# A change to a kernel

A Trainium2 kernel in raw Bass. Each change is traced through the code before it is run; then its result is given, and at the end why.

## The inputs

The reference program's inputs, by name, type and shape:

~~~text
x: float32 [1250, 1024]
src: int32 [21250]
dst: int32 [21250]
edge_type_8: int32 [21250]
L0_gnn_weight: float32 [8, 1024, 1024]
L0_gnn_root: float32 [1024, 1024]
L0_gnn_bias: float32 [1024]
L0_gnn_w_gate: float32 [2048, 1024]
L0_gnn_b_gate: float32 [1024]
L0_ffn_gate_w: float32 [8, 1024]
L0_ffn_w1: float32 [8, 1024, 256]
L0_ffn_w2: float32 [8, 256, 1024]
L0_ffn_w3: float32 [8, 1024, 256]
~~~

## The kernel

This version passes the check below. Parts that the changes do not touch are left out, as marked.

~~~python
import numpy as np
import concourse.bass as bass
from concourse import mybir
from contextlib import ExitStack
F32 = mybir.dt.float32
F32R = mybir.dt.float32r
BF16 = mybir.dt.bfloat16
I32 = mybir.dt.int32
U32 = mybir.dt.uint32
ALU = mybir.AluOpType
ACT = mybir.ActivationFunctionType
AX = mybir.AxisListType
P = 128
# ... lines 14 to 16 left out
def shapes(x, src, weight, w1, gate_w):
# ... lines 18 to 20 left out
    s["R"] = weight.shape[0]
    s["X"], _, s["H"] = w1.shape
    s["NT"] = -(-s["N"] // P)
    s["NP"] = s["NT"] * P
    s["KC"] = s["D"] // P
# ... lines 26 to 35 left out
def build_program(nc, x, src, dst, edge_type, weight, root, bias, w_gate, b_gate,
                  gate_w, w1, w2, w3, out):
    s = shapes(x, src, weight, w1, gate_w)
    N, D, R, X, H, NT, NP, KC, HC = (s[k] for k in ("N", "D", "R", "X", "H", "NT", "NP", "KC", "HC"))
    E, EFULL, EREST, ECOLS, ET, MT, MTE = (
        s[k] for k in ("E", "EFULL", "EREST", "ECOLS", "ET", "MT", "MTE"))
    LASTP = N - (NT - 1) * P
    HALF = D // 2
    assert ET % 4 == 0 and ECOLS >= EFULL + (EREST > 0) and HALF == BANK and D == 1024 and R == 8 and X == 8
    KEYS = NP * R
    BT = NT * R
    with ExitStack() as ctx:
        banks = ctx.enter_context(nc.psum_tensor("banks", [P, 8 * BANK], F32))
        psum = [banks[:, i * BANK:(i + 1) * BANK] for i in range(8)]
        def sem(name):
            return ctx.enter_context(nc.semaphore(name))
        size = {F32: 4, F32R: 4, BF16: 2, I32: 4, U32: 4}
        class Zone:
            def __init__(self, start, length):
                self.at, self.end, self.start = start, start + length, start
            def put(self, name, shape, dt):
                n = size[dt] * int(np.prod(shape[1:]))
                n = -(-n // 32) * 32
                assert self.at + n <= self.end, (name, self.at + n - self.end)
                t = nc.alloc_sbuf_tensor_at(name, shape, dt, offset=self.at)
                self.at += n
                return t
        KB = 1024
# ... lines 64 to 66 left out
        OFF_T = base + 185 * 32
        OFF_STAGE = OFF_T + 80 * KB
        OFF_YOUT = OFF_STAGE + 8 * KB
        OFF_W0 = OFF_YOUT + 8 * KB
        OFF_W1 = OFF_W0 + 32 * KB
        OFF_END = OFF_W1 + 32 * KB
# ... lines 73 to 79 left out
        tile_block = keep.put("tile_block", [P, ET], I32)
        tri = keep.put("tri", [P, P], BF16)
        ones = keep.put("ones", [P, P], BF16)
        acc = nc.alloc_sbuf_tensor_at("acc", [P, NT * D], F32, offset=OFF_END)
# ... lines 84 to 90 stand in the diff
        YX = dram("YX", (2, NP, D))
        INV = dram("INV", (KEYS, 1))
        SORTED = dram("SORTED", (P * (ET + 1), 3), I32)
        XN2 = dram("XN2", (NP, D))
# ... lines 95 to 99 left out
            def step(ins):
                count[0] += 1
                ins.then_inc(done, 1)
                eng.wait_ge(done, count[0])
            return step
        xhi = nc.alloc_sbuf_tensor_at("xhi", [P, KC, NP], F32R, offset=OFF_T)
        xlo = nc.alloc_sbuf_tensor_at("xlo", [P, KC, NP], F32R, offset=OFF_T + 4 * KC * NP)
# ... lines 107 to 114 left out
        before = z2t.put("before", [P, NT, ECOLS], F32)
# ... lines 116 to 130 left out
        x_first = nc.alloc_sbuf_tensor_at("x_first", [P, XA, D], F32, offset=OFF_W1)
# ... lines 132 to 138 left out
        xin = [sem(f"x_loaded{j}") for j in range(NT)]
# ... lines 140 to 148 left out
        stage = nc.alloc_sbuf_tensor_at("w_stage", [P, 2, 2, HALF], F32, offset=OFF_STAGE)
        w_early = nc.alloc_sbuf_tensor_at("w_early", [P, 2, 2, HALF], F32, offset=OFF_YOUT)
        yout = nc.alloc_sbuf_tensor_at("y_out", [P, 4, HALF], F32, offset=OFF_YOUT)
        whi = [nc.alloc_sbuf_tensor_at(f"whi{h}", [P, KC, HALF], F32R, offset=o)
               for h, o in enumerate((OFF_W0, OFF_W1))]
        wlo = [nc.alloc_sbuf_tensor_at(f"wlo{h}", [P, KC, HALF], F32R, offset=o + 16 * KB)
               for h, o in enumerate((OFF_W0, OFF_W1))]
        z2b = Zone(z2.at, LIMIT - z2.at)
        CPQ, SORT_R = 7, 2
        SG1 = ECOLS // (SORT_R * CPQ)
        assert SORT_R * SG1 * CPQ == ECOLS and SG1 % 2 == 0
# ... lines 160 to 166 stand in the diff
        z1 = Zone(OFF_END, LIMIT - OFF_END)
        s2hi = z1.put("s2hi", [P, KH, HN], F32R)
        s2lo = z1.put("s2lo", [P, KH, HN], F32R)
        s4hi = z1.put("s4hi", [P, KH, HN], F32R)
        s4lo = z1.put("s4lo", [P, KH, HN], F32R)
        half_v = [nc.alloc_sbuf_tensor_at(f"half_v{i}", [P, HALF], F32, offset=OFF_YOUT + 2 * KB * i) for i in range(4)]
        half_v.append(z1.put("half_v4", [P, HALF], F32))
        def summed_at(name, t):
# ... lines 175 to 181 stand in the diff
        half_u = [z1w.put(f"half_u{i}", [P, HALF], F32) for i in range(TR)]
        half_y = [z1w.put("half_y0", [P, HALF], F32),
                  nc.alloc_sbuf_tensor_at("half_y1", [P, HALF], F32, offset=OFF_STAGE + 6 * KB)]
        raw_n = 3
        raw = nc.alloc_sbuf_tensor_at("raw_chunk", [P, raw_n, HALF], F32, offset=OFF_STAGE)
        ring_hi = [nc.alloc_sbuf_tensor_at(f"ring_hi{i}", [P, KH, HALF], F32R, offset=OFF_W0 + 16 * KB * i)
                   for i in range(2)]
        ring_lo = [nc.alloc_sbuf_tensor_at(f"ring_lo{i}", [P, KH, HALF], F32R, offset=OFF_W0 + 16 * KB * i + 8 * KB)
                   for i in range(2)]
        whi3 = nc.alloc_sbuf_tensor_at("whi3", [P, KC, HALF], F32R, offset=OFF_W0)
# ... lines 192 to 198 stand in the diff
        CHAIN_A, ALONE, CHAIN_B, CHAIN_C = (0, 1, 2, 3, 4), (5, 6, 7, 0, 1), (2, 3, 4, 5, 6), (7, 0, 1, 2, 3)
        PRODUCT_BANKS = (CHAIN_A, CHAIN_A, ALONE, CHAIN_B, CHAIN_B, CHAIN_C, CHAIN_C)
        FIRST_HALF = R0 * 2 * NT
        def right(n, k):
            r, p = R0 + n // 7, n % 7
            w = TW[(r - R0) * D:(r - R0 + 1) * D, :] if p in (2, 3, 5, 6) else weight[r]
            low, wide = p in (1, 4, 5, 6), p in (3, 4, 5)
# ... lines 206 to 213 stand in the diff
        T_STEPS = 8 * (R - R0)
        t_stored = [16 + 64 * len(range(i, T_STEPS, TS)) for i in range(TS)]
        t_made, x21_moved = sem("t_weights_made"), sem("x21_moved")
        q_hi, q_lo, tile_done = sem("ring_hi_written"), sem("ring_lo_written"), sem("product_tiles_done")
        copied, summed = sem("product_tiles_copied"), sem("product_tiles_summed")
        s_raw, s_hi, s_ready = sem("x_sums_raw"), sem("x_sums_hi"), sem("x_sums_ready")
        OUTS = 48
        hy_out = [sem(f"half_y_stored{i}") for i in range(2)]
        YB, COUNT_BANK = 4, psum[7]
# ... lines 223 to 230 left out
        w_hi, w_lo = sem("w_hi_written"), sem("w_lo_written")
        y_ready, y_evac = sem("y_ready"), sem("y_evacuated")
        y_out = [sem(f"y_stored{i}") for i in range(YB)]
        cols_ready, cols_used, places_ready = (
            sem("onehots_ready"), sem("onehots_used"), sem("edge_places_ready"))
        acc_set, inv_ready, bias_in = (
            sem("acc_set"), sem("inv_ready"), sem("bias_loaded"))
        RANK_AFTER = ((0, NT - 1), (1, 3))
        FIRST_SPLITS, FIRST_LOADS = (3, 5, 7, 8), (4, 6, 8, 9)
        def w_rows(w, q, h):
            return w[2 * q * P:(2 * q + 2) * P, h * HALF:(h + 1) * HALF].rearrange("(k p) n -> p k n", p=P)
        z3 = Zone(OFF_W1 + 16 * KB, 16 * KB)
        after_acc = OFF_END + 4 * NT * D
        GR, HR, SR, SG = 6, 3, 4, 2
        gath_at = [OFF_W0 + 16 * KB + 4 * D * i for i in range(4)] + [z3.start, OFF_YOUT + 4 * KB]
        gath = [nc.alloc_sbuf_tensor_at(f"gathered{i}", [P, D], F32, offset=o) for i, o in enumerate(gath_at)]
        glo = [nc.alloc_sbuf_tensor_at(f"glo{i}", [P, D], F32R, offset=o) for i, o in enumerate(gath_at)]
# ... lines 248 to 250 left out
        LAG_SPLIT, LAG_OUT, LEAD = 3, 4, 2 * KC
# ... lines 252 to 255 left out
        g_in, G0 = pool_moved, [16 * n for n in pool_moves]
        assert GR == len(pool_moved)
        sel_ready, g_hi, g_lo, g_used, acc_done = (
            sem("sel_ready"), sem("rows_hi"), sem("rows_lo"), sem("edge_tiles_used"), sem("pairs_accumulated"))
        def steps():
            a, b = [(NT - 2, k) for k in range(KC)], [(NT - 1, k) for k in range(KC)]
            order = [(j, k) for j in range(NT - 2) for k in range(KC)] + a[:3]
            for k in range(3, KC):
                order += [b[k - 3], a[k]]
            order += b[KC - 3:]
            half, t, later = NT * KC, 0, {}
            for c in range(4 * half):
# ... lines 268 to 274 left out
                if k == KC - 1:
# ... lines 276 to 279 left out
        wghi = nc.alloc_sbuf_tensor_at("wghi", [P, KC, D], F32R, offset=OFF_T)
        wglo = nc.alloc_sbuf_tensor_at("wglo", [P, KC, D], F32R, offset=OFF_T + 32 * KB)
        za, zb, zc = (Zone(OFF_T + 64 * KB, 16 * KB), Zone(OFF_YOUT, OFF_W1 - OFF_YOUT),
# ... lines 283 to 286 left out
        zb.at += 8 * KB
# ... lines 288 to 406 left out
        def shift_logits(v, step, a, b):
            logits = LOGITS[:, a * X:b * X].rearrange("p (j e) -> p j e", e=X)
            step(v.tensor_reduce(red[:, 0, a:b], logits, AX.X, ALU.max))
            v.tensor_tensor(lg[:, a:b], logits, red[:, 0, a:b].unsqueeze(2).to_broadcast([P, b - a, X]),
                            ALU.subtract).then_inc(rt_lg, 1)
# ... lines 412 to 427 left out
        with nc.Block() as block:
            @block.sync
            def _(sp):
# ... lines 431 to 442 left out
                def load_x(*tiles):
                    for j in tiles:
                        if j == NT - 1:
                            sp.wait_ge(start_set, 1)
                        sp.dma_start(x_tile(j)[:rows(j)], x[j * P:j * P + rows(j), :]).then_inc(xin[j], 16)
# ... lines 448 to 456 left out
                def relation(r, first=False, last=False):
                    for h in range(2):
                        after = FIRST_LOADS if first and h == 0 else (0, 2, 4, 6)
                        for j in range(NT):
                            store(r, h, j)
                            if j in after:
                                q = after.index(j) + 2
                                r2, h2 = (r, h + 1) if q < 4 else (r, h + 2)
                                if h2 >= 2:
                                    r2, h2 = r2 + 1, h2 - 2
                                if not (last and r2 > r):
                                    load(r2, h2, q % 4)
                            if last and h == 0 and j == NT - 2:
                                sp.wait_ge(w_lo, R0 * 8)
                                for c in range(raw_n):
                                    load_raw(c)
                            if last and h == 1 and j < 8:
                                load_raw(raw_n + j)
                def load_raw(c):
# ... lines 476 to 478 left out
                    if c == 2 * KH:
                        for i in range(TS):
                            sp.wait_ge(t_moved[i], t_stored[i])
                    sp.dma_start(raw[:, c % raw_n], right(n, k)).then_inc(raw_in[c % raw_n], 16)
                def store_quarter(n, i):
                    s, p = n // 7, n % 7
                    at, done = (R0 + s) * NP + i * P, s * 5 * TR + i + 1
                    if p == 1:
                        sp.wait_ge(copied, (2 * s + 1) * TR + i + 1)
                        sp.dma_start(Y[at:at + P, 0:HALF], half_v[i][:]).then_inc(row_moved[i], 16)
                    if p == 4:
                        sp.wait_ge(summed, done + 2 * TR)
                        sp.dma_start(Y[at:at + P, HALF:D], half_y[i % 2][:]).then_inc(hy_out[i % 2], 16)
                    if p == 5:
                        sp.wait_ge(summed, done + 3 * TR)
                        sp.dma_start(Y[at + HN:at + HN + P, HALF:D], half_v[i][:]).then_inc(row_moved[i], 16)
                    if p == 6:
                        sp.wait_ge(summed, done + 4 * TR)
                        sp.dma_start(Y[at + HN:at + HN + P, 0:HALF], half_u[i][:]).then_inc(row_moved[i], 16)
                relation(0, first=True)
                sp.wait_ge(lo_done, 2 * NT)
                for a, part in enumerate((xhi, xlo)):
                    sp.dma_start(X21[a].rearrange("p (k n) -> p k n", n=HN),
                                 quarter(part, 1, 0).bitcast(F32)).then_inc(x21_moved, 16)
                for r in range(1, R0):
                    relation(r, last=(r == R0 - 1))
                for n in range(SN):
                    ahead = [c for c in range(KH * (n + 2) - 1, KH * (n + 3) - 1) if KH * 3 - 1 <= c < KH * SN]
                    for i in range(TR):
# ... lines 508 to 513 left out
                        if n == SN - 2 and i == 2:
                            sp.wait_ge(hy_out[0], 16 * 3 * (R - R0))
                            sp.wait_ge(hy_out[1], 16 * 2 * (R - R0))
                            sp.wait_ge(q_lo, KH * SN)
                            load(R0, 0, 0, True)
                            load(R0, 0, 1, True)
                def load3(g, q):
                    n = 4 * (g - 1) + q
                    if n < 2:
                        sp.wait_ge(w_lo, R0 * 8 + 4)
# ... lines 524 to 542 left out
                for g in range(4):
                    for j in range(NT):
# ... lines 545 to 564 left out
                        sp.dma_start(YX[g // 2, j * P:(j + 1) * P, (g % 2) * HALF:(g % 2 + 1) * HALF],
                                     yout[:, j % 2]).then_inc(y_out3[j % 2], 16)
                        if g == 0 and j < 2:
                            part = (xhi, xlo)[j]
                            sp.dma_start(quarter(part, 1, 0).bitcast(F32),
                                         X21[j].rearrange("p (k n) -> p k n", n=HN)).then_inc(x21_moved, 16)
# ... lines 571 to 601 left out
            def _(act):
# ... lines 603 to 633 left out
                split_hi(0, 0, 3, True)
                x_hi(1)
                root_of(2)
                root_of(3)
# ... lines 638 to 645 stand in the diff
                        beside_x = first and h == 0
                        after = FIRST_SPLITS if beside_x else (0, 2, 4, 6)
                        for j in range(NT):
                            evacuate(r, h, j, first)
                            if beside_x and j + 2 < NT:
                                x_hi(j + 2)
# ... lines 652 to 659 stand in the diff
                                split_hi(*((r, 1) if h == 0 else (r + 1, 0)), after.index(j), first and h == 0)
                            if 1 <= r <= SORT_R:
# ... lines 662 to 672 stand in the diff
                    if m >= TS:
                        act.wait_ge(t_moved[m % TS], 16 + 64 * (m // TS))
                    s, k, part = m // 8, m // 2 % KH, m % 2
                    for a in range(2):
                        rows_of = weight[R0 + s][a * HALF + k * P:a * HALF + (k + 1) * P, :]
                        act.dma_start(t_set[:, m % TS, a], rows_of.rearrange("p (b n) -> p b n", b=2)
                                      [:, :, part * TQ:(part + 1) * TQ]).then_inc(t_moved[m % TS], 16)
                def t_store(m):
                    s, k, part = m // 8, m // 2 % KH, m % 2
                    act.wait_ge(t_made, 4 * m + 4)
                    for a in range(2):
# ... lines 684 to 693 stand in the diff
                    if c == 0:
                        act.wait_ge(y_ready, FIRST_HALF - NT)
                    if n >= 2 and k == 0:
# ... lines 697 to 704 stand in the diff
                    act.wait_ge(tile_done, TR * n + i + 1)
                    if s:
                        act.wait_ge(row_moved[i], OUTS * s)
                    if p == 1 and not s and i < YB:
                        act.wait_ge(y_out[i], 16 * (R0 * 2 * NT // YB))
                    nc.scalar.activation((half_u if p == 0 else half_v)[i][:], psum[CHAIN_A[i]][:],
                                         ACT.Copy).then_inc(copied, 1)
                def root_part(q):
                    place, arrived, count = staged(R0, 0, q)
                    act.wait_ge(arrived, count)
                    act.wait_ge(tile_done, TR * (SN - 1))
                    nc.scalar.activation(whi3[:, 2 * q:2 * q + 2, :], place, ACT.Copy).then_inc(w_hi, 1)
# ... lines 717 to 722 stand in the diff
                            chunk_hi(KH * (n + 1) + i)
                        if n == SN - 1 and i < 4:
# ... lines 725 to 732 stand in the diff
                        act.wait_ge(w_free, 3 * (g - 1) + q + 1)
                    else:
                        act.wait_ge(y_ready3, g * NT)
                    nc.scalar.activation(whi3[:, 2 * q:2 * q + 2, :], stage[:, q % 2], ACT.Copy).then_inc(w_hi3, 1)
# ... lines 737 to 742 left out
                def evacuate3(g, j):
                    act.wait_ge(y_ready3, g * NT + j + 1)
                    if g * NT + j < 2:
                        act.wait_ge(row_moved[j], OUTS * (R - R0))
# ... lines 747 to 756 left out
                def split_hi4(n):
# ... lines 758 to 760 left out
                    nc.scalar.activation(wghi[:, 2 * q:2 * q + 2, h * HALF:(h + 1) * HALF], place,
# ... lines 762 to 788 left out
                nc.scalar.activation(gw_t[:], psum[7][:, 0:KC * X].rearrange("p (k e) -> p k e", e=X),
# ... lines 790 to 800 left out
            def _(dve):
                v = nc.vector
                def split_lo(r, h, q):
                    dve.wait_ge(w_hi, r * 8 + h * 4 + q + 1)
                    v.tensor_tensor(wlo[h][:, 2 * q:2 * q + 2, :], staged(r, h, q)[0],
                                    whi[h][:, 2 * q:2 * q + 2, :].bitcast(F32), ALU.subtract).then_inc(w_lo, 1)
                def columns(r, part, first=False):
                    g = (r - 1) * SG1 + part
                    if not first:
                        dve.wait_ge(cols_used, g)
                    at = slice(g * CPQ, (g + 1) * CPQ)
                    def equal(out, n, column):
                        return v.tensor_tensor(out, iota[:, 0:n].unsqueeze(1).to_broadcast([P, CPQ, n]),
                                               column[:, at].unsqueeze(2).to_broadcast([P, CPQ, n]), ALU.is_equal)
                    equal(oh_khi[:], BT, key_hi)
                    equal(oh_klo[:], P, key_lo).then_inc(cols_ready, 1)
                def t_make(m):
                    b11, b12, b21, b22 = (t_set[:, m % TS, a, b] for a in range(2) for b in range(2))
                    dve.wait_ge(t_moved[m % TS], 16 + 64 * (m // TS) + 32)
                    v.tensor_tensor(b22, b22, b12, ALU.subtract).then_inc(t_made, 1)
                    v.tensor_tensor(b12, b12, b11, ALU.subtract).then_inc(t_made, 1)
                    dve.wait_ge(t_made, 4 * m + 2)
                    v.tensor_tensor(b11, b22, b11, ALU.add).then_inc(t_made, 1)
                    dve.wait_ge(t_made, 4 * m + 3)
                    v.tensor_tensor(b21, b21, b11, ALU.subtract).then_inc(t_made, 1)
                def edge_places():
# ... lines 827 to 869 left out
                    for g, js in enumerate(groups):
# ... lines 871 to 874 left out
                        for n, j in enumerate(js):
# ... lines 876 to 889 left out
                    step(v.tensor_tensor(fval[:, 0], fval[:, 0], fval[:, 1], ALU.subtract))
                    v.tensor_tensor(place_at[:], fval[:, 0], posf[:], ALU.add).then_inc(places_ready, 1)
                step1 = chain(dve)
                v.memset(x_last[96:P, NT - 1 - XA, :], 0.0).then_inc(start_set, 1)
                step1(v.memset(src_i[:], 0))
                step1(v.memset(typ_i[:], 0))
                v.memset(dst_i[:], -1).then_inc(start_set, 1)
                step1(v.memset(ones_f[:], 1.0))
                def normalize(g):
                    a, b = LN_GROUPS[g]
                    for j in range(a, b):
                        dve.wait_ge(xin[j], 16)
                        v.bn_stats(stat[:, j, 0, :], x_tile(j)[:, 0:HALF])
                        step1(v.bn_stats(stat[:, j, 1, :], x_tile(j)[:, HALF:D]))
                        step1(v.bn_aggr(aggr[:, j, :], stat[:, j, :, :].rearrange("p a b -> p (a b)")))
                    v.tensor_scalar(tmp10[:, 0, a:b], aggr[:, a:b, 1], EPS, None, ALU.add).then_inc(var_ready, 1)
                    step1(v.tensor_copy(mean[:, a:b], aggr[:, a:b, 0]))
                    dve.wait_ge(sqrt_ready, g + 1)
                    dve.wait_ge(var_ready, g + 1)
                    step1(v.reciprocal(tmp10[:, 2, a:b], tmp10[:, 1, a:b]))
                    step1(v.tensor_tensor(tmp10[:, 3, a:b], tmp10[:, 2, a:b], tmp10[:, 2, a:b], ALU.mult))
                    step1(v.tensor_tensor(tmp10[:, 3, a:b], tmp10[:, 3, a:b], tmp10[:, 0, a:b], ALU.mult))
                    step1(v.tensor_scalar(tmp10[:, 3, a:b], tmp10[:, 3, a:b], -0.5, 1.5, ALU.mult, ALU.add))
                    step1(v.tensor_tensor(rstd[:, a:b], tmp10[:, 3, a:b], tmp10[:, 2, a:b], ALU.mult))
                    for j in range(a, b):
                        v.tensor_scalar(x_tile(j), x_tile(j), mean[:, j:j + 1], rstd[:, j:j + 1],
                                        ALU.subtract, ALU.mult).then_inc(norm_ready, 1)
                def x_lo(*tiles):
                    for n in (n for j in tiles for n in (2 * j, 2 * j + 1)):
# ... lines 919 to 921 left out
                        v.tensor_tensor(xlo[at], psum[4 + n % 4][:].rearrange("p (k n) -> p k n", k=4),
                                        xhi[at].bitcast(F32), ALU.subtract).then_inc(lo_done, 1)
                normalize(0)
                split_lo(0, 0, 0)
                normalize(1)
                split_lo(0, 0, 1)
                x_lo(0)
                split_lo(0, 0, 2)
                split_lo(0, 0, 3)
# ... lines 931 to 933 left out
                for j in range(NT):
                    if j + 2 < NT:
                        x_lo(j + 2)
                    if j + 4 < len(LN_GROUPS):
                        normalize(j + 4)
# ... lines 939 to 962 stand in the diff
                    v.tensor_tensor(ring_lo[n % 2][:, k], raw[:, c % raw_n], ring_hi[n % 2][:, k].bitcast(F32),
                                    ALU.subtract).then_inc(q_lo, 1)
                def f(part):
                    return part[:].bitcast(F32)
                def both(out, a, b, op):
                    return v.tensor_tensor(out[:], f(a), f(b), op)
                def less_hi(m, hi, low, total):
# ... lines 970 to 1017 stand in the diff
                    dve.wait_ge(tile_done, TR * n + i + 1)
                    if p == 2:
                        dve.wait_ge(copied, 2 * s * TR + i + 1)
                        ins = v.tensor_tensor(half_u[i][:], bank[:], half_u[i][:], ALU.add)
# ... lines 1022 to 1035 left out
                    ins.then_inc(summed, 1)
                def root_low(q):
                    dve.wait_ge(w_hi, R0 * 8 + q + 1)
                    v.tensor_tensor(wlo3[:, 2 * q:2 * q + 2, :], staged(R0, 0, q)[0],
# ... lines 1040 to 1046 stand in the diff
                                root_low(q)
                        if n % 7 >= 2:
                            sum_tile(n, i)
                v = nc.vector
                def split_lo3(g, q):
                    dve.wait_ge(w_hi3, 4 * (g - 1) + q + 1)
                    v.tensor_tensor(wlo3[:, 2 * q:2 * q + 2, :], stage[:, q % 2],
                                    whi3[:, 2 * q:2 * q + 2, :].bitcast(F32), ALU.subtract).then_inc(w_lo3, 1)
# ... lines 1055 to 1062 left out
                def edges_lo(t):
                    dve.wait_ge(g_hi, t + 1)
                    v.scalar_tensor_tensor(glo[t % GR][:], gath[t % GR][:], edge_w[:, t:t + 1],
                                           ghi[:, t % HR].bitcast(F32), ALU.mult, ALU.subtract).then_inc(g_lo, 1)
# ... lines 1067 to 1075 left out
                dve.wait_ge(row_moved[4], OUTS * (R - R0))
# ... lines 1077 to 1090 left out
                def split_lo4(n):
                    h, q = n // 4, n % 4
                    dve.wait_ge(w_hi4, n + 1)
                    at = (slice(None), slice(2 * q, 2 * q + 2), slice(h * HALF, (h + 1) * HALF))
                    v.tensor_tensor(wglo[at], wg_staged(n)[0], wghi[at].bitcast(F32), ALU.subtract).then_inc(w_lo4, 1)
# ... lines 1096 to 1098 left out
                def u_low(j):
                    for g in range(2):
                        dve.wait_ge(uhi_done, 2 * j + g + 1)
                        at = (slice(None), j % 2, slice(g * BANK, (g + 1) * BANK))
                        v.tensor_tensor(ulo[at], psum[g][:], uhi[at].bitcast(F32), ALU.subtract).then_inc(ulo_done, 1)
                def x_norm(j):
                    i = j % 2
                    dve.wait_ge(x_in[i], 16 * (j // 2 + 1))
                    v.tensor_scalar(xn[:, i], xr[:, i], mean[:, j:j + 1], rstd[:, j:j + 1],
                                    ALU.subtract, ALU.mult).then_inc(xn_done, 1)
                def finish(j):
# ... lines 1110 to 1118 left out
                    step1(v.tensor_tensor(th[:, i], th[:, i], zg[:, i], ALU.mult))
# ... lines 1120 to 1130 left out
                    step1(v.tensor_scalar(rs[:, 1:2], ag2[:, 1:2], EPS, None, ALU.add))
                    step1(v.tensor_scalar(rs_i[:, 0:1], rs[:, 1:2].bitcast(I32), 1, None, ALU.arith_shift_right))
                    step1(v.tensor_scalar(rs_i[:, 1:2], rs_i[:, 0:1], -1.0, float(0x5F3759DF), ALU.mult, ALU.add))
                    y = rs_i[:, 1:2].bitcast(F32)
                    for n in range(3):
                        step1(v.scalar_tensor_tensor(rs[:, 2:3], y, rs[:, 0:1], y, ALU.mult, ALU.mult))
                        step1(v.scalar_tensor_tensor(rs[:, 3:4], rs[:, 2:3], 1.5, y, ALU.add, ALU.mult))
                        y = rs[:, 3:4]
                    v.tensor_scalar(xn2[:, i], x1[:, i], ag2[:, 0:1], rs[:, 3:4],
                                    ALU.subtract, ALU.mult).then_inc(xn2_done, 1)
# ... lines 1141 to 1161 left out
                shift_logits(v, step1, 0, EARLY)
                step1(v.tensor_scalar(past[:, 0:1], lanes[:], float(LASTP), float(X), ALU.is_ge, ALU.mult))
# ... lines 1164 to 1166 left out
                step1(v.tensor_scalar(lane_row[:], lanes[:], 1.0, None, ALU.add))
                step1(v.tensor_scalar(tok_f[:], iota[:, 0:NT], float(P), lane_row[:], ALU.mult, ALU.add))
# ... lines 1169 to 1171 left out
                step1(choose(v, step1, 0, EARLY))
                step1(v.tensor_copy(sc[:, 0, 0:EARLY], top[:, 0:EARLY, 0:2]))
                step1(v.tensor_tensor(sc[:, 1, 0:EARLY], top[:, 0:EARLY, 0:2], sc[:, 0, 0:EARLY].bitcast(F32), ALU.subtract))
            @block.gpsimd
            def _(pool):
# ... lines 1177 to 1195 left out
                pool.dma_start(SORTED[0:P * ET, :].rearrange("(p t) a -> p t a", t=ET), edges[:]).then_inc(list_back, 16)
                pool.wait_ge(list_back, 16)
                for c in range(SCOLS):
                    if c >= LF:
                        pool.wait_ge(list_moved[c % LF], 16 * (c // LF))
                    nc.gpsimd.indirect_dma_start(
                        out=SORTED, out_offset=bass.IndirectOffsetOnAxis(ap=place_at[:, c:c + 1], axis=0),
                        in_=entry[:, c], in_offset=None).then_inc(list_moved[c % LF], 16)
                for i in range(LF):
# ... lines 1205 to 1211 stand in the diff
                    nc.gpsimd.indirect_dma_start(
                        out=edge_w[:, t:t + 1], out_offset=None, in_=INV,
                        in_offset=bass.IndirectOffsetOnAxis(ap=edges[:, t, 2:3], axis=0)).then_inc(w_gathered[t % 2], 16)
                for i in range(2):
                    pool.wait_ge(w_gathered[i], 16 * (LISTED[i] + ET // 2))
                pool.wait_ge(tile_done, TR * (SN - 4))
                pool.dma_start(acc[:, 0:D], bias.partition_broadcast(P)).then_inc(bias_in, 16)
                pool.wait_ge(bias_in, 16)
                for j in range(1, NT):
                    if j == TR:
                        pool.wait_ge(tile_done, TR * (SN - 2))
                    nc.gpsimd.tensor_copy(acc[:, j * D:(j + 1) * D], acc[:, 0:D]).then_inc(acc_set, 1)
                for i in range(YB):
                    pool.wait_ge(y_out[i], 16 * (R0 * 2 * NT // YB))
                for i in range(TR):
                    pool.wait_ge(row_moved[i], OUTS * (R - R0))
                pool.wait_ge(hy_out[0], 16 * 3 * (R - R0))
                pool.wait_ge(hy_out[1], 16 * 2 * (R - R0))
                pool.wait_ge(tile_done, TR * SN)
# ... lines 1231 to 1237 left out
                for j in range(NT):
# ... lines 1239 to 1241 left out
                    nc.gpsimd.tensor_tensor(th[:, i], th[:, i], xn[:, i], ALU.subtract).then_inc(diff_done, 1)
# ... lines 1243 to 1246 left out
            def _(pe):
                def product(r, h, j, first=False, sorts=False):
# ... lines 1249 to 1255 left out
                    for k in range(KC):
# ... lines 1257 to 1260 left out
                        ins = pe.matmul(psum[slot][:], xlo[:, k, at], whi[h][:, k], start=False, stop=(k == KC - 1))
                        if k == KC - 1:
                            ins.then_inc(y_ready, 1)
                        c = (h * NT + j) * KC + k
                        part = c * SG1 // (2 * NT * KC)
                        if sorts and (c + 1) * SG1 // (2 * NT * KC) > part:
                            columns(r, part, r == 1 and part == 0, r == SORT_R and part == SG1 - 1)
                def columns(r, part, first=False, last=False):
                    pe.wait_ge(cols_ready, (r - 1) * SG1 + part + 1)
                    for i in range(CPQ):
                        ins = pe.matmul(COUNT_BANK[:, 0:BT], oh_klo[:, i], oh_khi[:, i], start=first and i == 0,
                                        stop=last and i == CPQ - 1, skip_group_check=True)
                    ins.then_inc(cols_used, 1)
                def ranks(left, done):
                    pe.wait_ge(onehot_ready, 1)
                    for g, js in enumerate(groups):
# ... lines 1277 to 1292 left out
                def relation(r, sorts, start=False):
                    for h in range(2):
                        for j in range(NT):
                            product(r, h, j, start, sorts)
                            if start and h == 0 and j + 2 < NT:
                                turn(j + 2)
                            if start and (h, j) == RANK_AFTER[0]:
                                ranks(ones, totals_done)
                            if start and (h, j) == RANK_AFTER[1]:
                                pe.wait_ge(totals_read, 1)
                                ranks(tri, tri_done)
                relation(0, False, start=True)
                for r in range(1, R0):
                    relation(r, r <= SORT_R)
                def bank_free(n, i):
# ... lines 1308 to 1315 left out
                    if p == 2 and i in (1, 2):
                        pe.wait_ge(inv_ready, 1)
# ... lines 1318 to 1324 left out
                        pe.wait_ge(summed, sums + TR + i + 1)
                    if p == 5 and i < 3:
                        pe.wait_ge(summed, sums + i + 3)
                    if p == 5 and i >= 3:
# ... lines 1329 to 1335 stand in the diff
                    more = p in (1, 4, 6)
                    if LEFT_READY[p]:
                        pe.wait_ge(s_ready, LEFT_READY[p])
                    for i in range(TR):
                        bank_free(n, i)
                        bank, at = psum[PRODUCT_BANKS[p][i]], slice(i * P, (i + 1) * P)
                        for k in range(KH):
                            if i == 0:
                                pe.wait_ge(q_lo, KH * n + k + 1)
                            pe.matmul(bank[:], hi[:, k, at], ring_hi[n % 2][:, k], start=(k == 0 and not more),
                                      stop=False, skip_group_check=True)
                            pe.matmul(bank[:], hi[:, k, at], ring_lo[n % 2][:, k], start=False, stop=False,
                                      skip_group_check=True)
                            ins = pe.matmul(bank[:], low[:, k, at], ring_hi[n % 2][:, k], start=False,
                                            stop=(k == KH - 1), skip_group_check=True)
                        ins.then_inc(tile_done, 1)
                def product3(g, j, k):
                    if k == 0 and g * NT + j < 2:
                        pe.wait_ge(summed, 5 * TR * (R - R0) - TR + CHAIN_C.index(j) + 1)
                    if k % 2 == 0 and g == 0 and j == 0:
                        pe.wait_ge(w_lo, R0 * 8 + k // 2 + 1)
                    if k == 0 and g * NT + j >= 2:
                        pe.wait_ge(y_evac3, g * NT + j - 1)
                    if g == 0 and j == TR and k == 0:
                        pe.wait_ge(x21_moved, 64)
# ... lines 1361 to 1365 left out
                    ins = pe.matmul(psum[j % 2][:], xlo[:, k, at], whi3[:, k], start=False, stop=(k == KC - 1))
                    if k == KC - 1:
# ... lines 1368 to 1370 left out
                def edges(t):
                    n = t // GROUP
                    if t == 0:
                        pe.wait_ge(summed, 5 * TR * (R - R0))
# ... lines 1375 to 1445 left out
        with nc.Block() as block:
# ... lines 1447 to 1563 left out
            def _(dve):
# ... lines 1565 to 1622 left out
                def split_w13(e, c):
# ... lines 1624 to 1626 left out
                    v.tensor_tensor(w13lo[:, e % 2, at], raw13[:, at], w13hi[:, e % 2, at].bitcast(F32),
                                    ALU.subtract).then_inc(w13_ready[c], 1)
                def split_w2(e):
# ... lines 1630 to 1632 left out
                    v.tensor_tensor(w2lo[:, e % 2], raw2[:], w2hi[:, e % 2].bitcast(F32), ALU.subtract).then_inc(w2_ready, 1)
# ... lines 1634 to 1811 left out
~~~

## The check

Each version is built for the chip and then run in the instruction-level simulator with its race detector on. The run must end, and the outputs must be finite and agree with the reference within bounds. A version can fail by a data race, a semaphore race, a deadlock, NaN or inf, wrong values, a read of memory that it has not written, or a refusal by the build. The simulator fills memory that was never written with NaN and refuses most reads of bytes that still belong to an earlier tile. The race detector takes semaphore waits and drains, with what follows from them, as order. Queue order serves between TensorE's matmuls and transposes, except in the row-tile case below; on another engine it does not order a compute instruction's write after an earlier compute instruction's read, whatever the distance. It also counts as data races, when nothing orders them, two engines on one PSUM bank and 32-partition quadrant, reads included; two matmuls from different row tiles of one tiling mode into one bank and quadrant; and two Pool instructions in which different Q7 cores both read or both write the same 16 partitions, the cores being counted from each operand's start partition. A wait on an engine's compute instruction covers its earlier compute instructions. Most reads of SBUF or PSUM bytes last written under another tensor's name are refused, padding included.

## Change 1, to the kernel above

~~~diff
--- before.py
+++ after.py
@@ -84,7 +84,7 @@
         def dram(name, shape, dt=F32):
             return nc.dram_tensor(name, shape, dt, kind="Internal").ap()
         Y = dram("Y", (R * NP, D))
-        R0 = R // 2
+        R0 = 3
         HN = NP // 2
         TW = dram("TW", ((R - R0) * D, D))
         X21 = dram("X21", (2, P, KC // 2 * HN))
@@ -160,7 +160,7 @@
         oh_klo = z2b.put("oh_klo", [P, CPQ, P], BF16)
         oh_khi = z2b.put("oh_khi", [P, CPQ, BT], BF16)
         inv = z2b.put("inv", [P, BT], F32)
-        TS, TQ = 3, HALF // 2
+        TS, TQ = 6, HALF // 2
         t_set = z2b.put("t_set", [P, TS, 2, 2, TQ], F32)
         KH, TR = KC // 2, NT // 2
         SN = 7 * (R - R0)
@@ -175,7 +175,6 @@
             return nc.alloc_sbuf_tensor_at(name, [P, KH, HN], F32, offset=t)
         s2sum, s4sum = summed_at("s2sum", OFF_END + 10 * KB), summed_at("s4sum", OFF_END + 30 * KB)
         s3sum = summed_at("s3sum", OFF_W1 + 10 * KB)
-        xlo_sum = nc.alloc_sbuf_tensor_at("xlo_sum", [P, KC, NP], F32, offset=OFF_T + 4 * KC * NP)
         z1w = Zone(OFF_W1, 32 * KB)
         s3hi = z1w.put("s3hi", [P, KH, HN], F32R)
         s3lo = z1w.put("s3lo", [P, KH, HN], F32R)
@@ -192,7 +191,6 @@
         wlo3 = nc.alloc_sbuf_tensor_at("wlo3", [P, KC, HALF], F32R, offset=OFF_W1)
         def quarter(x, a, b):
             return x[:, b * KH:(b + 1) * KH, a * HN:(a + 1) * HN]
-        s1sum = quarter(xlo_sum, 1, 0)
         LEFT = ((quarter(xhi, 0, 0), quarter(xlo, 0, 0)), (quarter(xhi, 0, 1), quarter(xlo, 0, 1)),
                 (s2hi, s2lo), (quarter(xhi, 1, 0), quarter(xlo, 1, 0)), (s4hi, s4lo), (s3hi, s3lo),
                 (quarter(xhi, 1, 1), quarter(xlo, 1, 1)))
@@ -206,8 +204,8 @@
             return w[low * HALF + k * P:low * HALF + (k + 1) * P, wide * HALF:(wide + 1) * HALF]
         pool_moved = [sem(f"pool_transfers_landed{i}") for i in range(6)]
         LF = 4
-        t_moved, list_moved, list_back, w_gathered = xin[6:6 + TS], pool_moved[:LF], pool_moved[LF], pool_moved[:2]
-        inv_stored = xin[6 + TS]
+        t_moved, list_moved, list_back, w_gathered = xin[6:] + xin[:2], pool_moved[:LF], pool_moved[LF], pool_moved[:2]
+        inv_stored = sem("counts_stored")
         SCOLS = EFULL + (EREST > 0)
         LISTED = [len(range(i, SCOLS, LF)) for i in range(LF)]
         pool_moves = [n + (ET // 2 if i < 2 else 0) for i, n in enumerate(LISTED)] + [2, 0]
@@ -638,8 +636,8 @@
                 def relation(r, first=False, last=False):
                     if r == 1:
                         act.wait_ge(places_ready, 1)
-                        t_load(0)
-                        t_load(1)
+                        for m in range(4):
+                            t_load(m)
                     elif 1 < r <= SORT_R:
                         t_turn((r - 1) * SG1)
                     for h in range(2):
@@ -652,8 +650,6 @@
                             if beside_x and j + 4 < len(LN_GROUPS):
                                 root_of(j + 4)
                             if last and h == 1:
-                                if j in (3, 6):
-                                    sum_hi((3, 6).index(j))
                                 if j < 8:
                                     chunk_hi(j)
                             elif j in after:
@@ -662,11 +658,6 @@
                                 for part in range(1, SG1):
                                     if t_time(part) == h * NT + j + 1:
                                         t_turn((r - 1) * SG1 + part)
-                            if last and h == 0 and j < 9:
-                                t_turn(SORT_R * SG1 + j)
-                            if last and h == 0 and j == 1:
-                                act.wait_ge(inv_ready, 1)
-                                act.dma_start(INV.rearrange("(a b) c -> a (b c)", b=BT), inv[:]).then_inc(inv_stored, 16)
                 def t_time(part):
                     return (part * 2 * NT * 10 // SG1 + 4) // 10
                 def t_load(m):
@@ -684,10 +675,13 @@
                         at = s * D + a * HALF + k * P
                         act.dma_start(TW[at:at + P, :].rearrange("p (b n) -> p b n", b=2)
                                       [:, :, part * TQ:(part + 1) * TQ], t_set[:, m % TS, a]).then_inc(t_moved[m % TS], 16)
-                def t_turn(m):
-                    t_store(m - 1)
-                    if m + 1 < T_STEPS:
-                        t_load(m + 1)
+                def t_turn(g):
+                    for m in (2 * g - 2, 2 * g - 1):
+                        if m < T_STEPS:
+                            t_store(m)
+                    for m in (2 * g + 2, 2 * g + 3):
+                        if m < T_STEPS:
+                            t_load(m)
                 def chunk_hi(c):
                     n, k = c // KH, c % KH
                     act.wait_ge(raw_in[c % raw_n], 16 * (c // raw_n + 1) + raw_first[c % raw_n])
@@ -697,8 +691,11 @@
                         act.wait_ge(tile_done, TR * (n - 1))
                     nc.scalar.activation(ring_hi[n % 2][:, k], raw[:, c % raw_n], ACT.Copy).then_inc(q_hi, 1)
                 def sum_hi(m):
-                    hi, total = ((s2hi, s2sum), (s4hi, s4sum), (s3hi, s3sum), (LEFT[3][0], s1sum))[m]
-                    act.wait_ge(s_raw, m + 1)
+                    hi, total = ((s2hi, s2sum), (LEFT[3][0], s4sum), (s3hi, s3sum), (s4hi, s4sum))[m]
+                    if m == 0:
+                        act.wait_ge(list_back, 32)
+                        act.wait_ge(inv_stored, 16)
+                    act.wait_ge(s_raw, (1, 2, 2, 3)[m])
                     nc.scalar.activation(hi[:], total[:], ACT.Copy).then_inc(s_hi, 1)
                 def copy(n, i):
                     s, p = n // 7, n % 7
@@ -717,6 +714,8 @@
                 relation(0, first=True)
                 for r in range(1, R0):
                     relation(r, last=(r == R0 - 1))
+                act.wait_ge(inv_ready, 1)
+                act.dma_start(INV.rearrange("(a b) c -> a (b c)", b=BT), inv[:]).then_inc(inv_stored, 16)
                 for n in range(SN):
                     for i in range(TR):
                         if 1 <= n < SN - 1 and i < KH:
@@ -725,8 +724,9 @@
                             root_part(i)
                         if n % 7 < 2:
                             copy(n, i)
-                        if n == 0 and i in (2, 4):
-                            sum_hi(i // 2 + 1)
+                        for m, at in enumerate(((0, 4), (0, 4), (1, 0), (2, 1))):
+                            if at == (n, i):
+                                sum_hi(m)
                 def split_hi3(g, q):
                     act.wait_ge(w_in3[q % 2], 16 * (2 * (g - 1) + q // 2 + 1))
                     if q < 3:
@@ -939,24 +939,8 @@
                     if j in FIRST_SPLITS:
                         split_lo(0, 1, FIRST_SPLITS.index(j))
                 edge_places()
-                SPLIT_PARTS, T_SORT = (0, 1, 3, 4), SORT_R * SG1
-                assert T_STEPS == T_SORT + 8
-                def relation(r, sorts, start=False):
-                    for h in range(2):
-                        for part in range(SG1 // 2):
-                            if sorts:
-                                g = (r - 1) * SG1 + h * SG1 // 2 + part
-                                columns(r, h * SG1 // 2 + part, g == 0)
-                                t_make(g)
-                            if part in SPLIT_PARTS and not (start and h == 0):
-                                split_lo(*((r, 1) if h == 0 else (r + 1, 0)), SPLIT_PARTS.index(part))
-                relation(0, False, start=True)
-                for r in range(1, 1 + SORT_R):
-                    relation(r, True)
-                step = step1
-                dve.wait_ge(cols_used, SG1 * SORT_R)
-                step(v.tensor_scalar(inv[:], COUNT_BANK[:, 0:BT], 1.0, None, ALU.max))
-                v.reciprocal(inv[:], inv[:]).then_inc(inv_ready, 1)
+                SPLIT_PARTS = (0, 1, 3, 4)
+                assert T_STEPS <= 2 * SORT_R * SG1 and SORT_R == R0 - 1
                 def chunk_lo(c):
                     n, k = c // KH, c % KH
                     dve.wait_ge(q_hi, c + 1)
@@ -970,48 +954,61 @@
                     dve.wait_ge(s_hi, m + 1)
                     both(low, total, hi, ALU.subtract).then_inc(s_ready, 1)
                 (a11h, a11l), (a12h, a12l), (a21h, a21l), (a22h, a22l) = LEFT[0], LEFT[1], LEFT[3], LEFT[6]
-                for r in range(1 + SORT_R, R0):
-                    for q in range(4):
-                        split_lo(r, 1, q)
-                        if r == R0 - 1:
-                            for m in (T_SORT + 2 * q, T_SORT + 2 * q + 1):
-                                t_make(m)
-                    if r < R0 - 1:
-                        for q in range(4):
-                            split_lo(r + 1, 0, q)
-                for i in range(TS):
-                    dve.wait_ge(t_moved[i], t_stored[i])
-                dve.wait_ge(inv_stored, 32)
-                dve.wait_ge(list_back, 32)
-                step(both(s4sum, a21h, a21l, ALU.add))
-                step(both(s4sum, s4sum, a22h, ALU.add))
-                step(both(s4sum, s4sum, a22l, ALU.add))
-                chunk_lo(0)
-                step(both(s2sum, s4sum, a11h, ALU.subtract))
-                both(s2sum, s2sum, a11l, ALU.subtract).then_inc(s_raw, 1)
-                chunk_lo(1)
-                chunk_lo(2)
-                less_hi(0, s2hi, s2lo, s2sum)
-                chunk_lo(3)
-                dve.wait_ge(s_ready, 1)
-                step(both(s4sum, a12h, s2hi, ALU.subtract))
-                step(both(s4sum, s4sum, s2lo, ALU.subtract))
-                both(s4sum, s4sum, a12l, ALU.add).then_inc(s_raw, 1)
-                chunk_lo(4)
-                chunk_lo(5)
-                less_hi(1, s4hi, s4lo, s4sum)
-                chunk_lo(6)
-                chunk_lo(7)
+                CHUNKS_AT = ((), (0,), (1, 2), (3, 4), (5,), (6, 7))
+                def sums_early(part):
+                    if part == 3:
+                        for i in range(TS):
+                            dve.wait_ge(t_moved[i], t_stored[i])
+                        step1(both(s4sum, a21h, a21l, ALU.add))
+                        step1(both(s4sum, s4sum, a22h, ALU.add))
+                    if part == 4:
+                        step1(both(s4sum, s4sum, a22l, ALU.add))
+                        step1(both(s2sum, s4sum, a11h, ALU.subtract))
+                    if part == 5:
+                        both(s2sum, s2sum, a11l, ALU.subtract).then_inc(s_raw, 1)
+                def relation(r, sorts, start=False, last=False):
+                    for h in range(2):
+                        for part in range(SG1 // 2):
+                            if sorts:
+                                g = (r - 1) * SG1 + h * SG1 // 2 + part
+                                columns(r, h * SG1 // 2 + part, g == 0)
+                                for m in (2 * g, 2 * g + 1):
+                                    if m < T_STEPS:
+                                        t_make(m)
+                            if part in SPLIT_PARTS and not (start and h == 0) and not (last and h == 1):
+                                split_lo(*((r, 1) if h == 0 else (r + 1, 0)), SPLIT_PARTS.index(part))
+                            if last and h == 1:
+                                for c in CHUNKS_AT[part]:
+                                    chunk_lo(c)
+                                sums_early(part)
+                relation(0, False, start=True)
+                for r in range(1, R0):
+                    relation(r, True, last=(r == R0 - 1))
+                step = step1
+                dve.wait_ge(cols_used, SG1 * SORT_R)
+                step(v.tensor_scalar(inv[:], COUNT_BANK[:, 0:BT], 1.0, None, ALU.max))
+                v.reciprocal(inv[:], inv[:]).then_inc(inv_ready, 1)
                 dve.wait_ge(y_ready, FIRST_HALF)
                 step(both(s3sum, a11h, a21h, ALU.subtract))
                 step(both(s3sum, s3sum, a21l, ALU.subtract))
+                dve.wait_ge(x21_moved, 32)
                 both(s3sum, s3sum, a11l, ALU.add).then_inc(s_raw, 1)
-                dve.wait_ge(x21_moved, 32)
-                step(both(s1sum, a21h, a21l, ALU.add))
-                step(both(s1sum, s1sum, a22h, ALU.add))
-                both(s1sum, s1sum, a22l, ALU.add).then_inc(s_raw, 1)
+                less_hi(0, s2hi, s2lo, s2sum)
+                chunk_lo(8)
+                chunk_lo(9)
+                less_hi(1, a21h, a21l, s4sum)
+                dve.wait_ge(s_ready, 2)
+                step(both(s4sum, a12h, s2hi, ALU.subtract))
+                chunk_lo(10)
+                chunk_lo(11)
+                step(both(s4sum, s4sum, s2lo, ALU.subtract))
+                both(s4sum, s4sum, a12l, ALU.add).then_inc(s_raw, 1)
                 less_hi(2, s3hi, s3lo, s3sum)
-                less_hi(3, a21h, a21l, s1sum)
+                chunk_lo(12)
+                chunk_lo(13)
+                less_hi(3, s4hi, s4lo, s4sum)
+                chunk_lo(14)
+                chunk_lo(15)
                 def sum_tile(n, i):
                     s, p = n // 7, n % 7
                     bank, at = psum[PRODUCT_BANKS[p][i]], s * 5 * TR + i + 1
@@ -1040,7 +1037,7 @@
                                     whi3[:, 2 * q:2 * q + 2, :].bitcast(F32), ALU.subtract).then_inc(w_lo, 1)
                 for n in range(SN):
                     for i in range(TR):
-                        if 1 <= n < SN - 1 and i < KH:
+                        if 3 <= n < SN - 1 and i < KH:
                             chunk_lo(KH * (n + 1) + i)
                         if n == SN - 1 and i < 3:
                             for q in ((0, 1), (2,), (3,))[i]:
@@ -1205,7 +1202,7 @@
                     pool.wait_ge(list_moved[i], 16 * LISTED[i])
                 pool.dma_start(edges[:], SORTED[0:P * ET, :].rearrange("(p t) a -> p t a", t=ET)).then_inc(list_back, 16)
                 pool.wait_ge(list_back, 32)
-                pool.wait_ge(inv_stored, 32)
+                pool.wait_ge(inv_stored, 16)
                 for t in range(ET):
                     if t >= 2:
                         pool.wait_ge(w_gathered[t % 2], 16 * (LISTED[t % 2] + t // 2))
@@ -1329,7 +1326,7 @@
                         pe.wait_ge(summed, sums + 2 * TR + i - 2)
                     if p == 6:
                         pe.wait_ge(summed, sums + 3 * TR + i + 1)
-                LEFT_READY = (0, 0, 1, 4, 2, 3, 0)
+                LEFT_READY = (0, 0, 1, 2, 4, 3, 0)
                 for n in range(SN):
                     p = n % 7
                     hi, low = LEFT[p]
~~~

### Trace

1. The hunks in order.
- R0: 4 becomes 3, so R-R0=5, SN=35, T_STEPS=40 and FIRST_HALF=60.
- TS: 3 becomes 6, so `t_set` grows from 12 to 24 KiB per partition.
- `xlo_sum` and `s1sum` go away.
- `t_moved` becomes `xin[6:] + xin[:2]`; `inv_stored` gets its own semaphore.
- ScalarE: four first loads, two stores and two loads per `t_turn`, `sum_hi` reordered, the INV store moved after the relations.
- VectorE: two `t_make` per sort part; sums and chunks 0 to 7 move into the last relation, chunks 8 to 15 into the prologue.
- Pool waits `inv_stored` for 16; LEFT_READY is permuted.

2. Sizes. The old `assert T_STEPS == T_SORT + 8` with 32 steps gives T_SORT=24, hence SG1=12. CHAIN_A has five entries, so TR=5, NT=10, NP=1280, HN=640 and KH=4. The new assert reads 40 <= 48 and 2 == 2. CHUNKS_AT has six entries for SG1//2=6 parts. Both hold.

3. Do six slots and their semaphores agree? `xin[6:] + xin[:2]` is 4+2 entries. Each holds 16 from its x load. A step adds 32 for two loads and 32 for two stores. `t_stored` is 16+64*7=464 for slots 0 to 3 and 16+64*6=400 for slots 4 and 5. `t_make` waits for 16+64*(m//6)+32, which only both loads can complete, since the stores follow `t_made`. The Trainium skill's DMA page says that only the full increment means the data landed, and these thresholds count both full loads. The early `dve.wait_ge(xin[j], 16)` precedes `places_ready`, which ScalarE awaits before its first load. `inv_stored` starts at zero, so 16 is right.

4. Does every t step run? ScalarE loads 0 to 3. `t_turn(1)` stores 0,1 and loads 4,5. `t_turn(2)` stores 2,3 and loads 6,7, waiting for slot 0 at 80, whose stores went out in turn 1. Turn 18 loads 38,39; turn 20 stores 38,39. VectorE makes 2g and 2g+1 for g=0..19. All forty are covered.

5. Can VectorE's wait on `t_moved` at part 3 of the last half hang? That is g=21. Turn 20 has t_time(8)=(133+4)//10=13, so ScalarE runs it at h=1, j=2. It needs steps made at g=19, which come before chunk 0 in that part. VectorE's g=21 needs `cols_used` 21, given by the PE in tile j=4. No link points back.

6. Chunks 0 to 7 in the last half. Stage loading waits `w_lo` 24; the last `split_lo(2,1,3)` is at g=16, which needs PE part 3, finished in tile 6 of h=0. `chunk_hi(0)` waits `y_ready` 50, freeing the W0 zone. Chunk 4 is made by ScalarE at j=4 and read by VectorE at part 9, whose `columns` are already issued. Chunk 7 is made at j=7, while PE tile 18 supplies `cols_used` 23. SP loads chunk 8 at j=5, after the stores of turn 20 at j=2. This chain closes.

7. Are the chunks complete? Prologue VectorE runs 8 to 15; the loop starts at n=3 with 16. ScalarE still makes 8 to 11 at n=1 and 12 to 15 at n=2. Nothing is skipped or repeated.

8. Order across ScalarE and VectorE in the prologue. At (0,4) `sum_hi(0)` needs s_raw 1, `sum_hi(1)` needs s_raw 2, which VectorE gives after `y_ready` 60 and `x21_moved` 32. VectorE then passes `less_hi(0)`, chunks 8 and 9 (ScalarE n=1, i=0,1, with `sum_hi(2)` between them needing only s_raw 2), `less_hi(1)`, chunks 10 and 11, then s_raw 3. ScalarE at (2,1) makes chunk 13 before `sum_hi(3)`, and VectorE takes chunk 13 before `less_hi(3)`. `chunk_hi(12)` waits `tile_done` 10, which needs q_lo 8 and copies. No cycle.

9. Is A21 overwritten too soon? `sum_hi(1)` writes `a21h` from `s4sum`. Its s_raw 2 follows VectorE's reads of `a21h` and `a21l` for `s3sum`, the X21 saves and all PE products. `less_hi(1)` then writes `a21l`. Product p=3 waits s_ready 2, matching the second `less_hi`. p=2 waits 1, p=4 waits 4 for `s4hi`/`s4lo`, p=5 waits 3. The permutation is right.

10. Is `s4sum` reused safely? Its first value is A21+A22, read for `s2sum` under a step, by ScalarE before s_hi 2, and by `less_hi(1)` before s_ready 2. VectorE waits s_ready 2, then writes A12-S2, which also orders `s2lo`. The arithmetic S4=A12-S2 is intact; S2=A21+A22-A11 and S3=A11-A21 are too.

11. Do early sums land on live bytes? `s2sum` is at OFF_END+10 to 20 KiB, `s4sum` at 30 to 40. They now precede the last `columns`, the counts and perhaps the list. The removed waits for `list_back` and `inv_stored` moved to `sum_hi(0)`, before `s2hi` at 0 to 10 KiB. `t_set` itself is covered by the `t_moved` waits. The one-hots and `inv` take 1792+1120+320=3232 bytes after `z2.at`. Where `z2.at` lies is in left-out lines, so whether they stay below 10 KiB is not printed; no printed line shows an overlap.

12. Removed work: `xlo_sum` and `s1sum` have no remaining printed reader. The INV store waits `inv_ready`, which follows `cols_used` 24; Pool awaits 16 before gathering INV. The bias write into `acc[:, 0:D]`, over `s2hi`, waits `TR*(SN-4)`=155 tiles; the last S2 product is n=30, ending at tile 155. The y counts 60/4=15 divide evenly.

13. Forecast: a pass is the likelier result. The riskiest new access is VectorE's early write of `s4sum` and `s2sum` in the last sort relation; `dve.wait_ge(t_moved[i], t_stored[i])` closes it for `t_set`, while the zone offsets of the other sort buffers remain unprinted. If it fails, a race on those bytes would be met first.

Verdict before the run: it passes the check (chance of passing: 73 in 100).

### Result

The version failed with a data race.

~~~text
RaceCondition: Single-core race (core 0)
WRITE(whi3_125) without proper synchronization with prior op READ(ring_hi0_121) which is PE instruction #3739, but this WRITE is only synchronized with PE instructions through #3736.
Prior Instruction I-13752 :  PE Matmult out=[dt.float32@banks_set+3584:[[4096, 128], [1, 512]]] in=[dt.float32r@ring_hi0_121_set:[[2048, 128], [1, 512]], dt.float32r@xlo_61_set+5760:[[10240, 128], [1, 128]]] start_tensor_calc=False stop_tensor_calc=False tile_size=(128, 128) tile_position=(0, 0) 
Current Instruction I-2111 : ACT Activation wait:S[product_tiles_done]>=170 out=[dt.float32r@whi3_125_set:[[4096, 128], [1, 1024]]] in=[dt.float32@w_stage_88_set:[[2048, 128], [1, 1024]], 0, 1, 0] func=ActivationFunctionType.Copy  update:S[w_hi_written]++1
~~~

## Trying a fix

The READ belongs to PE #3739. Its `xlo` offset 5760 is 4*1280+640, so k=0, i=0 of `quarter(xlo, 1, 1)`: the third matmul of a p=6 product. The WRITE is `root_part`, whose wait `TR*(SN-1)`=170 covers tiles of n=0..33, through #3736. The three matmuls after it open n=34. `R0 = 3` made SN 35 instead of 28, so the last product is even and reads `ring_hi[0]`/`ring_lo[0]`, at OFF_W0 to +16 KiB, exactly the bytes of `whi3`. Formerly n=27 read ring 1, above `whi3`. The repair must put the last product's ring in the upper 16 KiB. Shifting both ring offsets by SN's parity does so and keeps the overlap of root weights with the last product; waiting for 175 would give that up. `ring_lo` has the same slip.

~~~diff
--- before.py
+++ after.py
@@ -184,7 +184,7 @@
         raw_n = 3
         raw = nc.alloc_sbuf_tensor_at("raw_chunk", [P, raw_n, HALF], F32, offset=OFF_STAGE)
-        ring_hi = [nc.alloc_sbuf_tensor_at(f"ring_hi{i}", [P, KH, HALF], F32R, offset=OFF_W0 + 16 * KB * i)
+        ring_hi = [nc.alloc_sbuf_tensor_at(f"ring_hi{i}", [P, KH, HALF], F32R, offset=OFF_W0 + 16 * KB * ((i + SN) % 2))
                    for i in range(2)]
-        ring_lo = [nc.alloc_sbuf_tensor_at(f"ring_lo{i}", [P, KH, HALF], F32R, offset=OFF_W0 + 16 * KB * i + 8 * KB)
+        ring_lo = [nc.alloc_sbuf_tensor_at(f"ring_lo{i}", [P, KH, HALF], F32R, offset=OFF_W0 + 16 * KB * ((i + SN) % 2) + 8 * KB)
                    for i in range(2)]
         whi3 = nc.alloc_sbuf_tensor_at("whi3", [P, KC, HALF], F32R, offset=OFF_W0)
~~~

Ring 0 now lies at OFF_W0+16 KiB and ring 1 under `whi3`. The last user of ring 1 is n=33, covered by 170 tiles. Chunks 0 to 3 now land on `wlo[0]`, but `y_ready` 50 frees both halves of W0. Gathers over the upper half wait for 175 tiles. No size or count changes. The remaining risk is a later fault in left-out lines that depends on R0 or SN, hidden so far. Chance of passing: 85 in 100.

The patched version passed the check.

The run confirms that the swapped slots close the race and that it hid no second fault in this check; the patched version was not run on a chip. The patch cures the fault: the last product and the early root weights now use different bytes. It adds no wait and gives up neither their overlap nor any part of the change. Both ring lines had the slip, and both are mended; no run tested one alone.

## Why change 1 failed

The deciding rule is that a write must be ordered after the read of the same bytes. The Trainium skill's overview page says engines synchronize only through semaphores and calls unsynced access a real hazard. A chip could therefore multiply by root weights; not run there.

Before the change the last product, 27, read slot 1 at +16 KiB, and the wait at 135 covered slot 0's last reader, 26.

The trace in hindsight. No step visited `root_part`. Step 1 computed SN=35 but did not note that the parity flipped from 28. Step 7 counted chunks and closed with "Nothing is skipped or repeated", without asking which slot the last product reads or what else lies at `OFF_W0`. Step 12 recomputed one wait containing SN, `TR*(SN-4)`, and left `TR * (SN - 1)` alone.

The unstated assumption was that a wait written in SN stays sufficient when SN changes.

Step 13's riskiest place, the early `s4sum` and `s2sum` writes, is not the pair in the message, and the patched version passed with those lines untouched. The counts in steps 2 to 6 hold when redone.

To carry over. When a change alters the trip count of a two-slot ring, recompute which slot the last trip uses, and check each buffer laid over a slot against a wait that stops one trip short.
